# A change to a kernel

A Trainium2 kernel in raw Bass. Each change is traced through the code before it is run; then its result is given, and at the end why.

## The inputs

From the reference program:

~~~python
kernel_name = 'mk_flamingo_gated_d1_seqx_r4_f62d6f'
~~~

The reference program's inputs, by name, type and shape:

~~~text
x: float32 [16, 100, 512]
ctx_2048: float32 [16, 361, 512]
mask_BxS2_bf1: bool [16, 361]
g_xattn: float32 [1]
g_ffn: float32 [1]
L0_xattn_Wq: float32 [512, 512]
L0_xattn_Wk: float32 [512, 128]
L0_xattn_Wv: float32 [512, 128]
L0_xattn_Wo: float32 [512, 512]
L0_ffn_w_gate: float32 [2048, 512]
L0_ffn_w_up: float32 [2048, 512]
L0_ffn_w_down: float32 [512, 2048]
L0_ffn_ln_weight: float32 [2048]
~~~

## The kernel

This version passes the check below. Parts that the changes do not touch are left out, as marked.

~~~python
from contextlib import ExitStack
import concourse.bass as bass
from concourse import mybir
F32 = mybir.dt.float32
F32R = mybir.dt.float32r
BF16 = mybir.dt.bfloat16
U8 = mybir.dt.uint8
U16 = mybir.dt.uint16
ALU = mybir.AluOpType
ACT = mybir.ActivationFunctionType
AX_X = mybir.AxisListType.X
P = 128
B, SQ, D = 16, 100, 512
SK = 361
SKP = SK + 1
CT_BUFS = 3
G, HPG, DH = 4, 4, 32
H = G * HPG
HQ = HPG * SQ
C = D // P
CTW = C * SK + 1
F = 2048
FC = F // P
NJ = F // 512
T = B * SQ
NT, TAIL = T // P, T % P
KT = 121
KT_AT = [0, 120, 240]
KT_USED = [120, 120, 121]
UNITS = len(KT_AT) * G
PAIRS = H // 2
ROWS_S = 3 * DH + 5
ROWS = ROWS_S + 2
XG = 4
WCH = 3 * C
QCH = 1024
QN = WCH * F // QCH
MASKED = float(2 ** 100)
ROUND = float(1.5 * 2 ** 23)
MIDDLE = 2 ** 14
LN_EPS, Q_EPS, RMS_EPS = 1e-5, 1e-5, 1e-6
ABS_EARLY = 4
# ... lines 43 to 57 stand in the diff
    def at(offset, name, shape, dt):
        return nc.alloc_sbuf_tensor_at(name, shape, dt, offset=offset)
    def size(shape, dt):
# ... lines 61 to 64 left out
    def new(name, shape, dt):
        t = at(place[0], name, shape, dt)
        place[0] += size(shape, dt)
        return t
    def over(start, *specs):
        got = []
        for name, shape, dt in specs:
            got.append(at(start, name, shape, dt))
            start += size(shape, dt)
        return got, start
# ... lines 75 to 81 left out
    o_t = new("o_t", [P, HPG, T], F32)
    r_v = place[0]
    v_all = new("v_all", [KT, B, 3 * P], F32)
    r_c = place[0]
    ct = [new(f"ct{i}", [P, CTW], F32) for i in range(CT_BUFS)]
    cth0 = new("cth0", [P, CTW], F32R)
    ctl0 = new("ctl0", [P, CTW], F32R)
    wk_f = new("wk_f", [P, C, P], F32)
    wv_f = new("wv_f", [P, C, P], F32)
    wk_h = new("wk_h", [P, C, P], F32R)
    wk_l = new("wk_l", [P, C, P], F32R)
# ... lines 93 to 101 stand in the diff
    cth, ctl = [cth0, cth1], [ctl0, ctl1]
    end_a = place[0]
    (wq_f, wq_h, wq_l, xh1, abs_a0, abs_a1), e = over(
        r_w, ("wq_f", [P, C, D], F32), ("wq_h", [P, C, D], F32R), ("wq_l", [P, C, D], F32R),
        ("xh1", [P, C, HQ], F32R), ("abs_a0", [P, F], F32), ("abs_a1", [P, F], F32))
    assert e <= r_o
    (k_all,), e = over(r_w, ("k_all", [P, B, 2, SKP], F32R))
# ... lines 109 to 113 left out
    (xl0, xl1, xt0), e = over(r_v, ("xl0", [P, C, HQ], F32R), ("xl1", [P, C, HQ], F32R), ("xt0", [SQ, XG, D], F32))
    assert e <= r_c
    (xh0, xt1), r_x = over(r_p, ("xh0", [P, C, HQ], F32R), ("xt1", [SQ, XG, D], F32))
    assert r_x <= end_a
    xh, xl = [xh0, xh1], [xl0, xl1]
# ... lines 119 to 125 stand in the diff
    assert place[0] <= nc.sbuf_usable_end
    end_all = place[0]
    (aq_f,), e = over(r_x, ("aq_f", [ROWS, G, HQ], F32))
    (mask_u, mask_r), e = over(e, ("mask_u", [B, SK], U8), ("mask_r", [B, SK], F32R))
# ... lines 130 to 139 stand in the diff
        ("act1", [P, 512], F32), ("ident_b", [P, P], BF16))
    assert e <= r_c
    (h, z0, z1, yq, ob0, ob1, sq_junk), e = over(
        r_a, ("h", [P, F], F32), ("z0", [P, F], F32), ("z1", [P, F], F32), ("yq", [P, FC, P], BF16),
        ("ob0", [P, D], F32), ("ob1", [P, D], F32), ("sq_junk", [P, F // 2], F32))
    assert e <= end_all
# ... lines 146 to 167 left out
    q_scratch = nc.dram_tensor("q_scratch", [B, 2, P, HQ], F32, kind="Internal").ap()
    m_scratch = nc.dram_tensor("m_scratch", [B, SK], F32, kind="Internal").ap()
# ... lines 170 to 172 left out
    with ctx:
        def psum(name, shape):
            return ctx.enter_context(nc.psum_tensor(name, shape, F32))
        def sem(name):
            return ctx.enter_context(nc.semaphore(name))
        bank = [psum(f"bank{i}", [P, 512]) for i in range(4)]
        wide = [psum(f"wide{i}", [P, 2, 512]) for i in range(2)]
# ... lines 180 to 183 left out
        wo_in = sem("wo_in")
# ... lines 185 to 187 left out
        alibi_set = sem("alibi_set")
# ... lines 189 to 192 left out
        wo_high, wo_low = sem("wo_high"), sem("wo_low")
# ... lines 194 to 205 left out
        quant_loaded = [sem(f"quant_loaded{i}") for i in range(2)]
        quant_step, quant_done = sem("quant_step"), sem("quant_done")
        ct_in = [sem(f"ct_in{i}") for i in range(CT_BUFS)]
# ... lines 209 to 220 stand in the diff
        xb_in = [sem(f"xb_in{i}") for i in range(2)]
        oh_ready, ol_ready, wo_done = sem("oh_ready"), sem("ol_ready"), sem("wo_done")
# ... lines 223 to 234 left out
        def pairs_loop(eng, first, count, step):
            with eng.Fori(0, count // 2) as i:
                for j in range(2):
                    step(i * 2 + (first + j), (first + j) % 2, i + (first + j) // 2)
        def abs_buffer(n):
# ... lines 240 to 249 stand in the diff
            pairs_loop(eng, 3, 6, step)
            for t, rows in ((9, (P, P, P)), (10, (P, P, TAIL)), (11, (P, TAIL, 0)), (12, (TAIL, 0, 0))):
                step(t, t % 2, t // 2, *rows)
        block = ctx.enter_context(nc.Block())
        @block.sync
        def _(sp):
# ... lines 256 to 272 left out
            sp.dma_start(m_scratch, mask_r[:, :].bitcast(F32)).then_inc(mask_stored, 16)
            def store_q(s):
                sp.wait_ge(qh_ready, (s + 1) * HPG)
                sp.wait_ge(ql_ready, (s + 1) * HPG)
# ... lines 277 to 279 left out
            def load_ct(b):
# ... lines 281 to 283 left out
                sp.dma_start(ct[b % CT_BUFS][:, 0:C * SK], ctx_t[b].rearrange("(p c) s -> p (c s)", p=P)).then_inc(ct_in[b % CT_BUFS], 16)
            for s in range(B // XG):
                store_q(s)
                if s == 0:
# ... lines 288 to 346 stand in the diff
            def ffn_step(t, par, turn):
                load_xb(t + 2, par)
                store_out(t, par)
            pairs_loop(sp, 0, 10, ffn_step)
            load_xb(12, 0, TAIL)
# ... lines 352 to 357 left out
        def _(pool):
            def passed():
                pool.sem_inc(pool_passed, 1)
            def x_rstd(s, par, turn):
                pool.wait_ge(mv_done, (s + 1) * XG)
                passed()
                nc.gpsimd.tensor_scalar(var_eps[par][0:SQ, :], mv[par][0:SQ, 1:2 * XG:2], LN_EPS, None, ALU.add).then_inc(var_set, 1)
                pool.wait_ge(var_set, s + 1)
                nc.gpsimd.tensor_tensor(rstd[par][0:SQ, :], var_eps[par][0:SQ, :],
                                        minus_half[0:SQ, :].broadcast_to([SQ, XG]), ALU.pow).then_inc(rstd_set, 1)
# ... lines 368 to 372 left out
            pool.wait_ge(q_done, B // XG * HPG)
            def load_quant(n):
                nc.gpsimd.dma_start(quant_in[n % 2][:, :], w_ffn[n // 2, :, n % 2 * QCH:(n % 2 + 1) * QCH]).then_inc(quant_loaded[n % 2], 16)
            def quantise(n):
                buf = quant_in[n % 2][:, :]
                pool.wait_ge(quant_loaded[n % 2], (n // 2 + 1) * 16)
                nc.gpsimd.tensor_scalar(buf, buf, w_scale[:, n // 8:n // 8 + 1], ROUND, ALU.mult, ALU.add).then_inc(quant_step, 1)
                pool.wait_ge(quant_step, n * 2 + 1)
# ... lines 381 to 387 stand in the diff
                    load_quant(n + 2)
            load_quant(0)
            load_quant(1)
            for n in range(QN):
# ... lines 392 to 398 left out
            def o_low(t, rows=P):
                pool.wait_ge(oh_ready, t + 1)
                nc.gpsimd.tensor_tensor(ol[:, :, 0:rows], o_t[:, :, bass.ds(t * P, rows)], oh[:, :, 0:rows].bitcast(F32),
                                        ALU.subtract).then_inc(ol_ready, 1)
            def weigh(t, par, blocks, rows=P):
                for j in blocks:
# ... lines 405 to 408 left out
                    nc.gpsimd.tensor_tensor(z[par][0:rows, c], h[0:rows, c], lnw[0:rows, c], ALU.mult).then_inc(z_done, 1)
# ... lines 410 to 415 left out
            def keep_x1(t, par, turn, rows=P):
                pool.wait_ge(x1_ready, t + 1)
                if not (isinstance(t, int) and t < 2):
                    pool.wait_ge(out_stored[par], turn * 16)
# ... lines 420 to 436 left out
        def _(act):
            def copy_high(dst, src, scale=1.0):
                return nc.scalar.activation(dst, src, ACT.Identity, scale=scale)
# ... lines 440 to 468 left out
            copy_high(wk_h[:, :, :], wk_f[:, :, :]).then_inc(wk_high, 1)
# ... lines 470 to 483 left out
            def split_ctx(b):
# ... lines 485 to 487 left out
                copy_high(cth[b % 2][:, :], ct[b % CT_BUFS][:, :]).then_inc(cth_ready, 1)
            def ctx_step(b):
# ... lines 490 to 495 left out
                copy_high(v_all[:, b, :], bank[2 + b % 2][0:KT, 0:3 * P]).then_inc(v_ready, 1)
                act.wait_ge(k_done, b + 1)
                copy_high(k_all[:, b, 0, :], bank[b % 2][:, 0:SKP]).then_inc(kh_ready, 1)
# ... lines 499 to 502 left out
            load_abs(ABS_EARLY)
            split_ctx(0)
# ... lines 505 to 527 stand in the diff
                if not (isinstance(b, int) and b == 0):
                    act.wait_ge(o_ready, b)
                nc.scalar.activation(log_sum[:, :], sum_kept[:, :], ACT.Ln).then_inc(log_ready, 1)
            def inverse_sums(b):
                act.wait_ge(log_ready, b + 1)
                nc.scalar.activation(inv_sum[:, :], log_sum[:, :], ACT.Exp, scale=-1.0).then_inc(inv_ready, 1)
            def o_high(t, rows=P):
                if isinstance(t, int) and t < 2:
                    act.wait_ge(o_ready, 2 if t == 0 else B)
                if not (isinstance(t, int) and t == 0):
                    act.wait_ge(wo_done, t)
                copy_high(oh[:, :, 0:rows], o_t[:, :, bass.ds(t * P, rows)]).then_inc(oh_ready, 1)
            def xq_round(t, rows=P):
                act.wait_ge(scales_ready, t + 1)
                if not (isinstance(t, int) and t == 0):
                    act.wait_ge(xq_turned, t)
                nc.scalar.activation(xq_f[0:rows, :], xd[0:rows, :], ACT.Identity, bias=round_mid[0:rows],
                                     scale=f_s[0:rows]).then_inc(xq_rounded, 1)
            def xq_out(t, rows=P):
                act.wait_ge(xq_turned, t + 1)
# ... lines 548 to 579 stand in the diff
                if j == 0:
                    act.wait_ge(c_ready, t * 3 + 1)
                act.wait_ge(gu_done, t * NJ + (j + 1))
                if not (isinstance(t, int) and t == 0 and j < 2):
                    act.wait_ge(h_done, t * NJ + (j - 1))
                nc.scalar.activation(silu_g[j % 2][0:rows, :], wide[j % 2][0:rows, 0, :], ACT.Silu,
# ... lines 586 to 609 left out
            def ffn_step(t, par, turn, rows=P, ahead=P, ahead2=P):
                behind = not (isinstance(t, int) and t == 0)
# ... lines 612 to 634 left out
        def _(dve):
# ... lines 636 to 643 left out
            nc.vector.memset(ct[2][:, C * SK:CTW], 0.0).then_inc(pads_set, 1)
            def stats_x(s, par):
                if s > 0:
                    dve.wait_ge(x_in[par], 16 * ((s + 1) // 2))
                for k in range(XG):
                    if s == 0:
                        dve.wait_ge(x_first[k], 16)
                    nc.vector.bn_stats(bn6[par][0:SQ, 6 * k:6 * k + 6], xt[par][:, k, :]).then_inc(bn_done, 1)
                for k in range(XG):
                    dve.wait_ge(bn_done, XG * s + k + 1)
                    nc.vector.bn_aggr(mv[par][0:SQ, 2 * k:2 * k + 2], bn6[par][0:SQ, 6 * k:6 * k + 6]).then_inc(mv_done, 1)
            def norm_x(s, par):
                dve.wait_ge(rstd_set, s + 1)
                for k in range(XG):
                    nc.vector.tensor_scalar(xt[par][:, k, :], xt[par][:, k, :], mv[par][0:SQ, 2 * k:2 * k + 1],
                                            rstd[par][0:SQ, k:k + 1], ALU.subtract, ALU.mult).then_inc(xn_ready, 1)
            def x_low(s):
                for c in range(C):
                    dve.wait_ge(xh_ready, s * C + c + 1)
                    nc.vector.tensor_tensor(xl[s % 2][:, c, :], bank[c][:, 0:HQ], xh[s % 2][:, c, :].bitcast(F32), ALU.subtract).then_inc(xl_ready, 1)
            def q_low(s, heads):
                for h in heads:
                    dve.wait_ge(qh_ready, s * HPG + h + 1)
                    nc.vector.scalar_tensor_tensor(
                        out=qhl[s % 2][:, :, 1, h * SQ:(h + 1) * SQ], in0=bank4[h][:, 0:HQ].rearrange("p (b q) -> p b q", b=XG),
                        scalar=float(DH) ** -0.5, in1=qhl[s % 2][:, :, 0, h * SQ:(h + 1) * SQ].bitcast(F32),
                        op0=ALU.mult, op1=ALU.subtract).then_inc(ql_ready, 1)
            def constant_rows():
                for i in range(3):
                    nc.vector.tensor_copy(qs[i][96:101, :, :], aq_f[96:101, :, :]).then_inc(alibi_set, 1)
                    nc.vector.tensor_copy(ks[i][96:103, :, :], ak_f[96:103, :, :]).then_inc(alibi_set, 1)
            stats_x(0, 0)
            norm_x(0, 0)
            dve.wait_ge(wq_high, 1)
            nc.vector.tensor_tensor(wq_l[:, :, :], wq_f[:, :, :], wq_h[:, :, :].bitcast(F32), ALU.subtract).then_inc(wq_low, 1)
# ... lines 679 to 682 left out
            nc.vector.tensor_scalar(mask_r[:, :], mask_u[:, :], -1.0, MASKED, ALU.add, ALU.mult).then_inc(mask_set, 1)
            dve.wait_ge(wk_high, 1)
            nc.vector.tensor_tensor(wk_l[:, :, :], wk_f[:, :, :], wk_h[:, :, :].bitcast(F32), ALU.subtract).then_inc(wk_low, 1)
# ... lines 686 to 694 left out
            def ctx_low(b):
                dve.wait_ge(cth_ready, b + 1)
                nc.vector.tensor_tensor(ctl[b % 2][:, :], ct[b % CT_BUFS][:, :], cth[b % 2][:, :].bitcast(F32), ALU.subtract).then_inc(ctl_ready, 1)
            def ctx_step(b):
# ... lines 699 to 701 left out
                nc.vector.tensor_tensor(k_all[:, b, 1, :], bank[b % 2][:, 0:SKP], k_all[:, b, 0, :].bitcast(F32), ALU.subtract).then_inc(kl_ready, 1)
            def weight_sums():
                dve.wait_ge(abs_done, WCH)
                nc.vector.tensor_reduce(w_sum, w_abs.rearrange("p (m c) -> p m c", m=3), AX_X, ALU.add).then_inc(wstat, 1)
            def weight_scales():
                dve.wait_ge(w_total, 1)
                nc.vector.tensor_scalar(w_mean, wide[1][:, 1, 0:3], 1.0 / (D * F), Q_EPS, ALU.mult, ALU.max).then_inc(wstat, 1)
                dve.wait_ge(wstat, 2)
                nc.vector.reciprocal(w_scale, w_mean).then_inc(w_scale_set, 1)
                nc.vector.tensor_scalar(w_g, w_mean[:, 0:1], 1.0 / 127.0, None, ALU.mult).then_inc(wstat, 1)
                nc.vector.tensor_scalar(w_u, w_mean[:, 1:2], 1.0 / 127.0, None, ALU.mult).then_inc(wstat, 1)
                dve.wait_ge(gate_done, 1)
# ... lines 714 to 720 stand in the diff
                if b == 1:
                    constant_rows()
                if b == SCORES_STEP - 2:
                    weight_sums()
                if b == SCORES_STEP - 1:
                    weight_scales()
# ... lines 727 to 744 stand in the diff
                    dve.wait_ge(inv_ready, b + 1)
                    nc.vector.tensor_tensor(log_sum[:, :], sum_kept[:, :], inv_sum[:, :], ALU.mult).then_inc(newton_step, 1)
                elif step == 1:
                    dve.wait_ge(newton_step, b * 2 + 1)
                    nc.vector.scalar_tensor_tensor(out=log_sum[:, :], in0=log_sum[:, :], scalar=2.0, in1=inv_sum[:, :],
                                                   op0=ALU.subtract, op1=ALU.mult).then_inc(newton_step, 1)
                else:
                    dve.wait_ge(newton_step, b * 2 + 2)
# ... lines 753 to 770 stand in the diff
                dve.wait_ge(xb_in[par], turn * 16 + 16)
                if not (isinstance(t, int) and t < 2):
                    dve.wait_ge(x1_kept, t - 1)
                product = wide[0][:, 0, :] if isinstance(t, int) and t == 0 else bank[0][:, :]
                nc.vector.scalar_tensor_tensor(out=x1[par][r, :], in0=product[r, :], scalar=gate_t[r, 0:1], in1=xb[par][r, :],
                                               op0=ALU.mult, op1=ALU.add).then_inc(x1_ready, 1)
# ... lines 777 to 783 left out
            def center(t, par, rows=P):
# ... lines 785 to 788 left out
                nc.vector.tensor_scalar(xd[r, :], x1[par][r, :], f_mv[r, 0:1], None, ALU.subtract).then_inc(xd_ready, 1)
            def xd_largest(t, rows=P):
                r = slice(0, rows)
                dve.wait_ge(xd_ready, t + 1)
                nc.vector.tensor_reduce(f_am[r], xd[r, :], AX_X, ALU.max, apply_absolute_value=True).then_inc(scale_step, 1)
            def xq_scales(t, par, rows=P):
# ... lines 795 to 797 left out
                nc.vector.tensor_scalar(f_amc[r], f_am[r], f_rstd[r], Q_EPS, ALU.mult, ALU.max).then_inc(scale_step, 1)
                dve.wait_ge(scale_step, t * 3 + 2)
                nc.vector.reciprocal(f_inv[r], f_amc[r]).then_inc(scale_step, 1)
                nc.vector.tensor_scalar(f_cg[par][r], f_amc[r], w_g[r], None, ALU.mult).then_inc(c_ready, 1)
                dve.wait_ge(scale_step, t * 3 + 3)
                nc.vector.tensor_scalar(f_s[r], f_inv[r], f_rstd[r], 127.0, ALU.mult, ALU.mult).then_inc(scales_ready, 1)
# ... lines 804 to 827 left out
            def h_scales(t, par, rows=P):
# ... lines 829 to 831 left out
                nc.vector.tensor_scalar(f_f[r], f_r[r], f_c[par][r], None, ALU.mult).then_inc(rms_step, 1)
                dve.wait_ge(rms_step, n + 2)
                nc.vector.tensor_scalar(f_ym[r], f_zm[r], f_f[r], Q_EPS, ALU.mult, ALU.max).then_inc(rms_step, 1)
                dve.wait_ge(rms_step, n + 3)
                nc.vector.reciprocal(f_yi[r], f_ym[r]).then_inc(rms_step, 1)
                nc.vector.tensor_scalar(f_dq[par][r], f_ym[r], w_dg[r], None, ALU.mult).then_inc(dq_ready, 1)
                dve.wait_ge(rms_step, n + 4)
                nc.vector.tensor_scalar(f_qs[par][r], f_yi[r], f_f[r], 127.0, ALU.mult, ALU.mult).then_inc(qs_ready, 1)
            def second_sublayer(t, par, rows=P):
# ... lines 841 to 843 left out
                nc.vector.scalar_tensor_tensor(out=ob[par][r, :], in0=bank[1][r, :], scalar=f_dq[par][r], in1=ob[par][r, :],
                                               op0=ALU.mult, op1=ALU.add).then_inc(out_ready, 1)
            def ffn_step(t, par, turn, rows=P, ahead=P, ahead2=P):
# ... lines 847 to 861 left out
                largest(t, par, 1, rows)
                mean_square(t, par, rows)
# ... lines 864 to 871 stand in the diff
            x1_mean_var(0)
            center(0, 0)
# ... lines 874 to 880 stand in the diff
            second_sublayer(12, 0, TAIL)
        @block.tensor
        def _(pe):
            def three_pass(dst, pairs):
                last = len(pairs) * 3 - 1
                n = 0
                for (ah, al), (bh, bl) in pairs:
                    for a, b in ((ah, bh), (al, bh), (ah, bl)):
                        mm = nc.tensor.matmul(dst, a, b, start=(n == 0), stop=(n == last))
                        n += 1
                return mm
            def turn_x(s):
                for c in range(C):
                    for k in range(XG):
# ... lines 895 to 898 left out
                        mm = nc.tensor.transpose(bank[c][:, k * SQ:(k + 1) * SQ], xt[s % 2][:, k, c * P:(c + 1) * P], ident[0:SQ, 0:SQ])
                    mm.then_inc(xt_done, 1)
            def project_q(s, heads):
# ... lines 902 to 904 left out
                for h in heads:
                    if s > 0:
                        pe.wait_ge(ql_ready, HPG * (s - 1) + h + 1)
# ... lines 908 to 917 left out
            def ctx_step(b):
                tile = ct[b % CT_BUFS]
                pe.wait_ge(ct_in[b % CT_BUFS], 16 * (b // CT_BUFS + 1))
                if b >= 2:
                    pe.wait_ge(v_ready, b - 1)
                for kt, k0 in enumerate(KT_AT):
                    for c in range(C):
                        mm = nc.tensor.matmul(bank[2 + b % 2][0:KT, kt * P:(kt + 1) * P], tile[:, c * SK + k0:c * SK + k0 + KT],
                                              wv_f[:, c, :], start=(c == 0), stop=(c == C - 1))
                mm.then_inc(v_done, 1)
# ... lines 928 to 930 left out
                three_pass(bank[b % 2][:, 0:SKP], [((wk_h[:, c, :], wk_l[:, c, :]),
                                                    (cth[b % 2][:, c * SK:c * SK + SKP], ctl[b % 2][:, c * SK:c * SK + SKP]))
                                                   for c in range(C)]).then_inc(k_done, 1)
            def weight_totals():
# ... lines 935 to 1007 stand in the diff
                ctx_step(b)
                if b == SCORES_STEP - 1:
# ... lines 1010 to 1021 stand in the diff
                    pe.wait_ge(wo_low, 1)
                    pe.wait_ge(s_maxed, B * PAIRS)
                else:
                    pe.wait_ge(x1_ready, t)
                dst = wide[0][:, 0, :] if isinstance(t, int) and t == 0 else bank[0][:, :]
                three_pass(dst[0:rows, :], [((oh[:, h, 0:rows], ol[:, h, 0:rows]), (wo_h[:, h, :], wo_l[:, h, :]))
                                                for h in range(HPG)]).then_inc(wo_done, 1)
            def turn_xq(t, rows=P):
# ... lines 1030 to 1033 left out
                if isinstance(t, int) and t == 0:
                    pe.wait_ge(nm_ready, B)
                    pe.wait_ge(ident_set, 1)
                low = xq_f[:, :].bitcast(BF16)
                for c in range(C):
                    mm = nc.tensor.transpose(dst[:, c * P:c * P + rows], low[0:rows, 2 * c * P:2 * (c + 1) * P:2], ident_b[0:rows, 0:rows])
                mm.then_inc(xq_turned, 1)
            def gate_up(t, blocks, rows=P):
                for j in blocks:
                    if j == 0:
                        pe.wait_ge(xq_ready, t + 1)
                    if not (isinstance(t, int) and t == 0 and j < 2):
                        pe.wait_ge(h_done, t * NJ + (j - 1))
                    for m in range(2):
                        for c in range(C):
                            mm = nc.tensor.matmul(wide[j % 2][0:rows, m, :], xq[:, c, 0:rows],
                                                  w_q[:, m * C + c, 512 * j:512 * j + 512], start=(c == 0), stop=(c == C - 1))
                    mm.then_inc(gu_done, 1)
            def turn_y(t, par, n, rows=P):
# ... lines 1053 to 1055 left out
                for k in range(8):
                    f0 = 2 * (8 * n + k) * P
                    mm = nc.tensor.transpose(dst[:, k * P:k * P + rows], low[0:rows, f0:f0 + 2 * P:2], ident_b[0:rows, 0:rows])
                mm.then_inc(y_turned, 1)
            def down(t, n, rows=P):
# ... lines 1061 to 1063 left out
                for k in range(8 * n, 8 * n + 8):
                    mm = nc.tensor.matmul(bank[1][0:rows, :], yq[:, k, 0:rows], w_q[:, 2 * C + k // 4, (k % 4) * D:(k % 4 + 1) * D],
                                          start=(k == 0), stop=(k == FC - 1))
                if n == 1:
# ... lines 1068 to 1075 stand in the diff
                gate_up(t, (2,), rows)
                if behind:
                    turn_y(t - 1, 1 - par, 0)
                gate_up(t, (3,), rows)
                if behind:
                    turn_y(t - 1, 1 - par, 1)
                    down(t - 1, 0)
                if ahead:
# ... lines 1084 to 1096 stand in the diff
            down(12, 0, TAIL)
            down(12, 1, TAIL)
def _constants():
# ... lines 1100 to 1110 left out
    return rows_q.reshape(5, G, HQ), rows_k.reshape(7, G, SKP), np.eye(P, dtype=np.float32)
def kernel(x, ctx_2048, mask_BxS2_bf1, g_xattn, g_ffn, L0_xattn_Wq, L0_xattn_Wk, L0_xattn_Wv, L0_xattn_Wo,
# ... lines 1113 to 1121 left out
    gate_up = [np.asarray(w).T.reshape(C, P, F) for w in (L0_ffn_w_gate, L0_ffn_w_up)]
# ... lines 1123 to 1141 left out
~~~

## The check

Each version is built for the chip and then run in the instruction-level simulator with its race detector on. The run must end, and the outputs must be finite and agree with the reference within bounds. A version can fail by a data race, a semaphore race, a deadlock, NaN or inf, wrong values, a read of memory that it has not written, or a refusal by the build. The simulator fills memory that was never written with NaN and refuses most reads of bytes that still belong to an earlier tile.

## Change 1, to the kernel above

~~~diff
--- before.py
+++ after.py
@@ -43,15 +43,21 @@
 ABS_STEP = 1
 SCORES_STEP = 12
 SCORES_EACH = PAIRS // (B - SCORES_STEP)
-QK_STEPS = [6, 9, 11]
+QK_STEPS = {6: 0, 9: 1, 11: 3}
+SLOTS = 4
+LATE_SLOT = 2
+STEPS = B + 2
 STORED_K = 2 * SKP * 4
 QUANT_BYTES = QCH * 2
-OLD_PAIRS = 3
-NORMALISE_BEHIND = [1, 2, 3]
-BEHIND = {0: [("s", 1)], 1: [("v", 2)], 2: [("s", 2)],
-          3: [("t", 0), ("t", 1)], 4: [("t", 2), ("t", 3)], 5: [("t", 4), ("t", 5), ("v", 0), ("t", 6)],
-          6: [("t", 7), ("s", 0), ("t", 8)], 7: [("t", 9), ("v", 1), ("t", 10), ("t", 11)]}
-UNITS_OLD = sum(kind == "t" for u in range(OLD_PAIRS) for kind, _ in BEHIND[u])
+NORMALISE_BEHIND = {3: (0, 1), 5: (2,)}
+BEHIND = {0: [("t", 2, 4), ("t", 2, 5), ("pv", 2, 0), ("turn", 1, 0), ("t", 2, 6), ("t", 2, 7)],
+          1: [("t", 2, 8)],
+          2: [("t", 2, 9), ("t", 2, 10)],
+          3: [("t", 2, 11), ("pv", 2, 1)],
+          4: [("t", 1, 0)],
+          5: [("t", 1, 1), ("t", 1, 2), ("pv", 2, 2)],
+          6: [("t", 1, 3)],
+          7: []}
 def flamingo_block(nc, x, ctx_t, mask, gates, wq, wk, wv, wo, w_ffn, ln_w, alibi_q, alibi_k, eye, out):
     base = (nc.sbuf_base + 31) // 32 * 32
     place = [base]
@@ -93,9 +99,9 @@
     r_i = place[0]
     quant_in = [new(f"quant_in{i}", [P, QCH], F32) for i in range(2)]
     r_a = place[0]
-    qs = [new(f"qs{i}", [ROWS, G, HQ], F32R) for i in range(3)]
-    ks = [new(f"ks{i}", [ROWS, G, SKP], F32R) for i in range(3)]
-    v_slot = [new(f"v_slot{i}", [KT, 3 * P], F32) for i in range(3)]
+    (qs_late, ks_late), r_wo = over(r_c, ("qs_late", [ROWS, G, HQ], F32R), ("ks_late", [ROWS, G, SKP], F32R))
+    qs = [qs_late if i == LATE_SLOT else new(f"qs{i}", [ROWS, G, HQ], F32R) for i in range(SLOTS)]
+    ks = [ks_late if i == LATE_SLOT else new(f"ks{i}", [ROWS, G, SKP], F32R) for i in range(SLOTS)]
     r_p = place[0]
     p_t = new("p_t", [KT, UNITS, HQ], F32)
     (cth1, ctl1), e = over(r_p, ("cth1", [P, CTW], F32R), ("ctl1", [P, CTW], F32R))
@@ -119,7 +125,7 @@
     xt = [xt0, xt1]
     nm_q = new("nm_q", [SQ, 2 * H], F32R)
     nm_t = new("nm_t", [2 * H, SQ], F32R)
-    row_max = new("row_max", [SQ, H], F32)
+    row_max = [new(f"row_max{i}", [SQ, H], F32) for i in range(2)]
     inv_sum = new("inv_sum", [P, HQ], F32)
     sum_kept = new("sum_kept", [P, HQ], F32)
     log_sum = new("log_sum", [P, HQ], F32)
@@ -130,10 +136,12 @@
     assert e <= end_all
     (ak_f,), e = over(r_i, ("ak_f", [ROWS, G, SKP], F32))
     assert e <= r_a
-    (wo_f, wo_h, wo_l, lnw, oh, ol), e = over(
-        r_c, ("wo_f", [P, HPG, D], F32), ("wo_h", [P, HPG, D], F32R), ("wo_l", [P, HPG, D], F32R),
-        ("lnw", [P, F], F32), ("oh", [P, HPG, P], F32R), ("ol", [P, HPG, P], F32R))
+    (wo_f, wo_h, wo_l), e = over(
+        r_wo, ("wo_f", [P, HPG, D], F32), ("wo_h", [P, HPG, D], F32R), ("wo_l", [P, HPG, D], F32R))
     assert e <= r_i
+    (oh, ol), e = over(r_wo, ("oh", [P, HPG, P], F32R), ("ol", [P, HPG, P], F32R))
+    (lnw,), e = over(r_c, ("lnw", [P, F], F32))
+    assert e <= r_wo
     (xb0, xb1, x1_0, x1_1, xd, xq_f, xq, act0, act1, ident_b), e = over(
         r_v, ("xb0", [P, D], F32), ("xb1", [P, D], F32), ("x1_0", [P, D], F32), ("x1_1", [P, D], F32),
         ("xd", [P, D], F32), ("xq_f", [P, D], F32), ("xq", [P, C, P], BF16), ("act0", [P, 512], F32),
@@ -209,12 +217,11 @@
         cth_ready, ctl_ready = sem("cth_ready"), sem("ctl_ready")
         k_done, v_done, v_ready = sem("k_done"), sem("v_done"), sem("v_ready")
         kh_ready, kl_ready = sem("kh_ready"), sem("kl_ready")
-        qk_in = [sem(f"qk_in{i}") for i in range(3)]
-        v_in = [sem(f"v_in{i}") for i in range(3)]
+        qk_in = [sem(f"qk_in{i}") for i in range(SLOTS)]
         s_done, s_maxed = sem("s_done"), sem("s_maxed")
         nm_split, nm_turned, nm_ready, nm_in = sem("nm_split"), sem("nm_turned"), sem("nm_ready"), sem("nm_in")
         st_done, exp_done = sem("st_done"), sem("exp_done")
-        pv_value, pv_done, o_ready = sem("pv_value"), sem("pv_done"), sem("o_ready")
+        pv_done, o_ready = sem("pv_done"), sem("o_ready")
         log_ready, inv_ready, newton_step = sem("log_ready"), sem("inv_ready"), sem("newton_step")
         o_copied = sem("o_copied")
         lnw_in = sem("lnw_in")
@@ -240,10 +247,8 @@
             return n % 2 if n < ABS_EARLY else 2 + n % 2
         def abs_count(n):
             return (n if n < ABS_EARLY else n - ABS_EARLY) // 2 + 1
-        def triples_loop(eng, first, count, step):
-            with eng.Fori(0, count // 3) as i:
-                for j in range(3):
-                    step(i * 3 + (first + j), (first + j) % 3, i + (first + j) // 3)
+        def qk_count(b):
+            return 96 * (b // SLOTS + 1) + (48 if b % SLOTS == LATE_SLOT else 0)
         def ffn_steps(eng, step):
             for t in range(3):
                 step(t, t % 2, t // 2)
@@ -288,59 +293,55 @@
                     sp.wait_ge(pads_set, 1)
                 if s < CT_BUFS:
                     load_ct(s)
-            def load_qk(b, slot):
-                q, n = q_scratch[bass.ds(b, 1)], "o t (d g) n -> (o t d) g n"
+            def load_qk(b):
+                slot = b % SLOTS
+                q, n = q_scratch[b:b + 1], "o t (d g) n -> (o t d) g n"
                 for rows, src in ((qs[slot][0:2 * DH], q), (qs[slot][2 * DH:3 * DH], q[:, 0:1])):
                     sp.dma_start(rows.bitcast(F32), src.rearrange(n, g=G)).then_inc(qk_in[slot], 16)
                 for third, part in enumerate((0, 0, 1)):
                     sp.dma_start(ks[slot][DH * third:DH * (third + 1)].bitcast(F32),
-                                 k_all[:, bass.ds(b, 1), part, :].rearrange("p o n -> p (o n)").bitcast(F32)).then_inc(qk_in[slot], 16)
+                                 k_all[:, b, part, :].bitcast(F32)).then_inc(qk_in[slot], 16)
                 sp.dma_start(ks[slot][100:101, :, 0:SK].bitcast(F32),
-                             m_scratch[bass.ds(b, 1)].rearrange("(o g) n -> o g n", g=1).broadcast_to([1, G, SK])).then_inc(qk_in[slot], 16)
-            def load_v(b, slot):
-                sp.dma_start(v_slot[slot][:, :], v_all[:, bass.ds(b, 1), :].rearrange("p o n -> p (o n)")).then_inc(v_in[slot], 16)
+                             m_scratch[b:b + 1].rearrange("(o g) n -> o g n", g=1).broadcast_to([1, G, SK])).then_inc(qk_in[slot], 16)
             for b in range(B):
                 if b + CT_BUFS < B:
                     load_ct(b + CT_BUFS)
                 if b in QK_STEPS:
-                    i = QK_STEPS.index(b)
+                    i = QK_STEPS[b]
                     if i == 0:
                         sp.wait_ge(mask_stored, 16)
                         sp.wait_ge(alibi_set, 6)
                         for k in range(2):
                             sp.wait_ge(q_stored[k], 16 * (B // 2))
                     sp.wait_ge(kl_ready, i + 1)
-                    sp.wait_ge(v_ready, i + 1)
-                    load_qk(i, i)
-                    load_v(i, i)
+                    load_qk(i)
             sp.wait_ge(kl_ready, B)
-            sp.wait_ge(v_ready, B)
+            for rows, to, start in (((96, 101), qs_late, qs[0]), ((96, 100), ks_late, ks[0]), ((101, 103), ks_late, ks[0])):
+                sp.dma_start(to[rows[0]:rows[1]].bitcast(F32), start[rows[0]:rows[1]].bitcast(F32)).then_inc(qk_in[LATE_SLOT], 16)
+            load_qk(LATE_SLOT)
             sp.dma_start(wo_f[:, :, :], wo).then_inc(wo_in, 16)
-            sp.dma_start(lnw[:, :], ln_w.rearrange("(a n) -> a n", a=1).broadcast_to([P, F])).then_inc(lnw_in, 16)
-            def store_max(b, slot):
+            def store_max(b):
                 sp.wait_ge(nm_ready, b + 1)
                 for part in range(2):
-                    sp.dma_start(qs[slot][ROWS_S + part:ROWS_S + part + 1, :, :].bitcast(F32).rearrange("p g (h q) -> p (g h) q", h=HPG),
+                    sp.dma_start(qs[b % SLOTS][ROWS_S + part:ROWS_S + part + 1, :, :].bitcast(F32).rearrange("p g (h q) -> p (g h) q", h=HPG),
                                  nm_t[H * part:H * part + H, :].bitcast(F32)).then_inc(nm_in, 16)
-            def attention_step(b, slot, turn):
-                store_max(b - 1, (slot + 2) % 3)
-                if not (isinstance(b, int) and (b == 1 or b + 1 >= B)):
+            def attention_step(b):
+                store_max(b - 1)
+                if 2 <= b < B - 2:
                     sp.wait_ge(st_done, (b - 1) * UNITS)
-                    load_qk(b + 1, (slot + 1) % 3)
-                    sp.wait_ge(pv_done, (b - 1) * 3)
-                    load_v(b + 1, (slot + 1) % 3)
-            attention_step(1, 1, 0)
-            triples_loop(sp, 2, 12, attention_step)
-            for b in range(14, B):
-                attention_step(b, b % 3, b // 3)
-            sp.wait_ge(v_in[(B - 1) % 3], 16 * ((B - 1) // 3 + 1))
+                    load_qk(b + 2)
             def load_xb(t, par, rows=P):
                 if not (isinstance(t, int) and t < 2):
                     sp.wait_ge(x1_ready, t - 1)
                 sp.dma_start(xb[par][0:rows, :], x_rows[bass.ds(t * P, rows)]).then_inc(xb_in[par], 16)
-            load_xb(0, 0)
-            load_xb(1, 1)
-            attention_step(B, B % 3, B // 3)
+            for b in range(1, B + 1):
+                attention_step(b)
+                if b == 14:
+                    sp.wait_ge(pv_done, 36)
+                    load_xb(0, 0)
+                    load_xb(1, 1)
+            sp.wait_ge(st_done, (B - 1) * UNITS)
+            sp.dma_start(lnw[:, :], ln_w.rearrange("(a n) -> a n", a=1).broadcast_to([P, F])).then_inc(lnw_in, 16)
             def store_out(t, par, rows=P):
                 sp.wait_ge(out_ready, t + 1)
                 sp.dma_start(out_rows[bass.ds(t * P, rows)], ob[par][0:rows, :]).then_inc(out_stored[par], 16)
@@ -381,7 +382,7 @@
                 nc.gpsimd.tensor_scalar(buf, buf, ROUND + 1.0, ROUND - 1.0, ALU.min, ALU.max).then_inc(quant_step, 1)
                 pool.wait_ge(quant_step, n * 2 + 2)
                 b = min((QUANT_BYTES * (n + 1) - 1) // STORED_K, B - 1)
-                pool.wait_ge(qk_in[b % 3], 96 * (b // 3 + 1))
+                pool.wait_ge(qk_in[b % SLOTS], qk_count(b))
                 nc.gpsimd.tensor_scalar(w_q[:, n // 2, n % 2 * QCH:(n % 2 + 1) * QCH], buf, -ROUND, 1.0, ALU.add, ALU.mult).then_inc(quant_done, 1)
                 if n + 2 < QN:
                     pool.wait_ge(quant_done, n + 1)
@@ -505,23 +506,23 @@
             act.wait_ge(q_done, B // XG * HPG)
             for b in range(B):
                 ctx_step(b)
-            def exps(b, units, first=False):
+            def exps(b, *units):
                 for j in units:
                     act.wait_ge(st_done, b * UNITS + (j + 1))
-                    if j % G == 0 and not first:
+                    if j % G == 0 and b > 0:
                         act.wait_ge(pv_done, b * 3 - (2 - j // G))
                     nc.scalar.activation(p_t[:, j, :], bank[j % 2][0:KT, 0:HQ], ACT.Exp).then_inc(exp_done, 1)
-            def turned_max(b, first=False):
+            def turned_max(b):
                 act.wait_ge(nm_turned, b + 1)
-                if not first:
+                if b > 0:
                     act.wait_ge(nm_in, b * 32)
                 copy_high(nm_t[:, :], wide[1][0:2 * H, 0, 400:400 + SQ]).then_inc(nm_ready, 1)
             def keep_pv(b):
                 act.wait_ge(pv_done, b * 3 + 3)
-                if not (isinstance(b, int) and b == 0):
+                if b > 0:
                     act.wait_ge(newton_step, b * 2 - 1)
                 nc.scalar.activation(sum_kept[:, :], bank[3][:, 0:HQ], ACT.Identity).then_inc(o_copied, 1)
-                nc.scalar.activation(o_t[:, :, bass.ds(b * SQ, SQ)], bank[2][:, 0:HQ].rearrange("p (h q) -> p h q", h=HPG),
+                nc.scalar.activation(o_t[:, :, b * SQ:(b + 1) * SQ], bank[2][:, 0:HQ].rearrange("p (h q) -> p h q", h=HPG),
                                      ACT.Identity).then_inc(o_copied, 1)
             def log_sums(b):
                 act.wait_ge(o_copied, b * 2 + 1)
@@ -548,32 +549,36 @@
                 turned = (wide[1][:, 0, :] if isinstance(t, int) and t == 0 else bank[2][:, :]).bitcast(U16)
                 nc.scalar.activation(xq[:, :, 0:rows], turned[:, 0:C * P].rearrange("p (c n) -> p c n", c=C)[:, :, 0:rows],
                                      ACT.Identity, bias=minus_mid).then_inc(xq_ready, 1)
-            late, early = range(UNITS - UNITS_OLD, UNITS), range(UNITS - UNITS_OLD)
-            turned_max(0, first=True)
-            exps(0, early, first=True)
-            turned_max(1)
-            exps(0, late, first=True)
-            keep_pv(0)
-            exps(1, early)
-            act.wait_ge(wo_in, 16)
-            copy_high(wo_h[:, :, :], wo_f[:, :, :]).then_inc(wo_high, 1)
             def attention_step(b):
-                turned_max(b - 1)
-                exps(b - 2, late)
-                log_sums(b - 3)
-                inverse_sums(b - 3)
-                keep_pv(b - 2)
-                exps(b - 1, early)
-            with act.Fori(3, B) as b:
+                if b >= 2:
+                    exps(b - 2, 4, 5)
+                if b >= 3:
+                    log_sums(b - 3)
+                    inverse_sums(b - 3)
+                if b <= B:
+                    turned_max(b - 1)
+                if b == B + 1:
+                    xq_round(0)
+                if b >= 2:
+                    exps(b - 2, 6, 7)
+                if b == B + 1:
+                    xq_out(0)
+                if b >= 2:
+                    exps(b - 2, 8, 9, 10, 11)
+                if b <= B:
+                    exps(b - 1, 0, 1, 2)
+                if b >= 2:
+                    keep_pv(b - 2)
+                if b <= B:
+                    exps(b - 1, 3)
+            for b in range(1, STEPS):
                 attention_step(b)
-            o_high(0)
-            attention_step(B)
-            exps(B - 1, late)
-            log_sums(B - 2)
-            inverse_sums(B - 2)
-            xq_round(0)
-            xq_out(0)
-            keep_pv(B - 1)
+                if b == 3:
+                    act.wait_ge(wo_in, 16)
+                    copy_high(wo_h[:, :, :], wo_f[:, :, :]).then_inc(wo_high, 1)
+                if b == B - 2:
+                    act.wait_ge(wo_low, 1)
+                    o_high(0)
             log_sums(B - 1)
             inverse_sums(B - 1)
             def silu(t, par, j, rows=P):
@@ -714,7 +719,7 @@
                 nc.vector.tensor_scalar(w_dg, w_mean[:, 2:3], gate_t[:, 1:2], 1.0 / 127.0, ALU.mult, ALU.mult).then_inc(wstat, 1)
             def largest_scores(b, u):
                 dve.wait_ge(s_done, b * PAIRS + (u + 1))
-                nc.vector.tensor_reduce(row_max[:, 2 * u:2 * u + 2], wide[u % 2][0:SQ, :, 0:SK], AX_X, ALU.max).then_inc(s_maxed, 1)
+                nc.vector.tensor_reduce(row_max[b % 2][:, 2 * u:2 * u + 2], wide[u % 2][0:SQ, :, 0:SK], AX_X, ALU.max).then_inc(s_maxed, 1)
             ctx_low(0)
             for b in range(B):
                 ctx_step(b)
@@ -727,18 +732,13 @@
                 if b >= SCORES_STEP:
                     for u in range(SCORES_EACH):
                         largest_scores(0, (b - SCORES_STEP) * SCORES_EACH + u)
-            def maxima(b, among=()):
-                for u in range(PAIRS):
-                    largest_scores(b, u)
-                    if u in among:
-                        normalise(b - 3, among.index(u))
-            def split_max(b, first=False):
+            def split_max(b):
                 dve.wait_ge(s_maxed, b * PAIRS + PAIRS)
-                if not first:
+                if b > 0:
                     dve.wait_ge(nm_turned, b)
-                nc.vector.tensor_scalar(nm_q[:, 0:H], row_max[:, :], -1.0, None, ALU.mult).then_inc(nm_split, 1)
+                nc.vector.tensor_scalar(nm_q[:, 0:H], row_max[b % 2][:, :], -1.0, None, ALU.mult).then_inc(nm_split, 1)
                 dve.wait_ge(nm_split, b * 2 + 1)
-                nc.vector.scalar_tensor_tensor(out=nm_q[:, H:2 * H], in0=row_max[:, :], scalar=-1.0,
+                nc.vector.scalar_tensor_tensor(out=nm_q[:, H:2 * H], in0=row_max[b % 2][:, :], scalar=-1.0,
                                                in1=nm_q[:, 0:H].bitcast(F32), op0=ALU.mult, op1=ALU.subtract).then_inc(nm_split, 1)
             def normalise(b, step):
                 if step == 0:
@@ -753,18 +753,17 @@
                     o = o_t[:, :, bass.ds(b * SQ, SQ)]
                     nc.vector.scalar_tensor_tensor(out=o, in0=o, scalar=-1.0, in1=log_sum[:, :].rearrange("p (h q) -> p h q", h=HPG),
                                                    op0=ALU.mult, op1=ALU.mult).then_inc(o_ready, 1)
-            split_max(0, first=True)
-            maxima(1)
-            split_max(1)
-            def attention_step(b):
-                maxima(b, NORMALISE_BEHIND if not (isinstance(b, int) and b < 3) else ())
+            split_max(0)
+            for b in range(1, B):
+                for u in range(PAIRS):
+                    largest_scores(b, u)
+                    if b >= 3:
+                        for step in NORMALISE_BEHIND.get(u, ()):
+                            normalise(b - 3, step)
                 split_max(b)
-            attention_step(2)
-            attention_step(3)
-            dve.wait_ge(wo_high, 1)
-            nc.vector.tensor_tensor(wo_l[:, :, :], wo_f[:, :, :], wo_h[:, :, :].bitcast(F32), ALU.subtract).then_inc(wo_low, 1)
-            with dve.Fori(4, B) as b:
-                attention_step(b)
+                if b == 4:
+                    dve.wait_ge(wo_high, 1)
+                    nc.vector.tensor_tensor(wo_l[:, :, :], wo_f[:, :, :], wo_h[:, :, :].bitcast(F32), ALU.subtract).then_inc(wo_low, 1)
             def residual(t, par, turn, rows=P):
                 r = slice(0, rows)
                 dve.wait_ge(wo_done, t + 1)
@@ -864,8 +863,6 @@
                 if not (isinstance(t, int) and t == 0):
                     second_sublayer(t - 1, 1 - par)
                 h_scales(t, par, rows)
-            for step in range(3):
-                normalise(B - 3, step)
             residual(0, 0, 0)
             x1_stats(0, 0)
             nc.vector.tensor_copy(ident_b[:, :], ident[:, :]).then_inc(ident_set, 1)
@@ -874,7 +871,7 @@
             xd_largest(0)
             xq_scales(0, 0)
             h_factors(0, 0)
-            for b in (B - 2, B - 1):
+            for b in range(B - 3, B):
                 for step in range(3):
                     normalise(b, step)
             ffn_steps(dve, ffn_step)
@@ -935,73 +932,56 @@
                 pe.wait_ge(wstat, 1)
                 pe.wait_ge(ql_ready, B // XG * HPG)
                 nc.tensor.matmul(wide[1][:, 1, 0:3], ones_all[:, :], w_sum, start=True, stop=True).then_inc(w_total, 1)
-            def scores(b, slot, turn, u, first):
+            def scores(b, u):
                 if u == 0:
-                    pe.wait_ge(qk_in[slot], turn * 96 + 96)
-                if first and u == 1:
+                    pe.wait_ge(qk_in[b % SLOTS], qk_count(b))
+                if b == 0 and u == 1:
                     pe.wait_ge(w_scale_set, 1)
-                if not (first and u < 2):
+                if b > 0 or u > 1:
                     pe.wait_ge(s_maxed, b * PAIRS + (u - 1))
-                if u == 1 and not first:
+                if b > 0 and u == 1:
                     pe.wait_ge(nm_ready, b)
                 for k in range(2):
                     g, h = divmod(2 * u + k, HPG)
-                    mm = nc.tensor.matmul(wide[u % 2][0:SQ, k, 0:SKP], qs[slot][0:ROWS_S, g, h * SQ:(h + 1) * SQ],
-                                          ks[slot][0:ROWS_S, g, :], start=True, stop=True)
+                    mm = nc.tensor.matmul(wide[u % 2][0:SQ, k, 0:SKP], qs[b % SLOTS][0:ROWS_S, g, h * SQ:(h + 1) * SQ],
+                                          ks[b % SLOTS][0:ROWS_S, g, :], start=True, stop=True)
                 mm.then_inc(s_done, 1)
-            def scores_t(b, slot, j, first):
+            def scores_t(b, j):
                 kt, g = divmod(j, G)
                 if j == 0:
                     pe.wait_ge(nm_in, b * 32 + 32)
-                    if first:
+                    if b == 0:
                         pe.wait_ge(v_ready, B)
                         pe.wait_ge(kl_ready, B)
-                if not (first and j < 2):
+                if b > 0 or j > 1:
                     pe.wait_ge(exp_done, b * UNITS + (j - 1))
-                nc.tensor.matmul(bank[j % 2][0:KT, 0:HQ], ks[slot][:, g, KT_AT[kt]:KT_AT[kt] + KT], qs[slot][:, g, :],
+                nc.tensor.matmul(bank[j % 2][0:KT, 0:HQ], ks[b % SLOTS][:, g, KT_AT[kt]:KT_AT[kt] + KT], qs[b % SLOTS][:, g, :],
                                  start=True, stop=True).then_inc(st_done, 1)
-            def values(b, slot, kt, turn, first):
+            def values_and_sums(b, kt):
                 n = KT_USED[kt]
                 pe.wait_ge(exp_done, b * UNITS + G * (kt + 1))
-                if kt == 0:
-                    pe.wait_ge(v_in[slot], turn * 16 + 16)
-                    if not first:
-                        pe.wait_ge(o_copied, b * 2)
+                if kt == 0 and b > 0:
+                    pe.wait_ge(o_copied, b * 2)
                 for g in range(G):
-                    mm = nc.tensor.matmul(bank[2][32 * g:32 * g + 32, 0:HQ],
-                                          v_slot[slot][0:n, kt * P + DH * g:kt * P + DH * (g + 1)],
-                                          p_t[0:n, kt * G + g, :], start=(kt == 0), stop=(kt == 2), tile_position=(0, 32 * g))
-                mm.then_inc(pv_value, 1)
-            def sums(b, kt):
-                n = KT_USED[kt]
+                    nc.tensor.matmul(bank[2][32 * g:32 * g + 32, 0:HQ], v_all[0:n, b, kt * P + DH * g:kt * P + DH * (g + 1)],
+                                     p_t[0:n, kt * G + g, :], start=(kt == 0), stop=(kt == 2), tile_position=(0, 32 * g))
                 for g in range(G):
                     mm = nc.tensor.matmul(bank[3][32 * g:32 * g + 32, 0:HQ], ones_keys[0:n, :], p_t[0:n, kt * G + g, :],
                                           start=(kt == 0), stop=(kt == 2), tile_position=(0, 32 * g))
                 mm.then_inc(pv_done, 1)
-            def turn_maxima(b, first=False):
+            def turn_maxima(b):
                 pe.wait_ge(nm_split, b * 2 + 2)
-                if not first:
-                    pe.wait_ge(nm_ready, b)
                 nc.tensor.transpose(wide[1][0:2 * H, 0, 400:400 + SQ], nm_q[:, :].bitcast(F32), ident[0:SQ, 0:SQ]).then_inc(nm_turned, 1)
-            def behind(b, slot, turn, u):
-                old = 2 if u < OLD_PAIRS else 1
-                if isinstance(b, int) and not 0 <= b - old < B:
-                    return
-                first = isinstance(b, int) and b == old
-                slot_before = (slot - old) % 3
-                turn_before = turn - (1 if slot < old else 0)
-                for kind, n in BEHIND[u]:
+            def behind(b, u):
+                for kind, old, n in BEHIND[u]:
+                    if not 0 <= b - old < B:
+                        continue
                     if kind == "t":
-                        scores_t(b - old, slot_before, n, first)
-                    elif kind == "v":
-                        values(b - old, slot_before, n, turn_before, first)
+                        scores_t(b - old, n)
+                    elif kind == "pv":
+                        values_and_sums(b - old, n)
                     else:
-                        sums(b - old, n)
-            def attention_step(b, slot, turn):
-                for u in range(PAIRS):
-                    scores(b, slot, turn, u, isinstance(b, int) and b == 0)
-                    behind(b, slot, turn, u)
-                turn_maxima(b, isinstance(b, int) and b == 0)
+                        turn_maxima(b - old)
             pe.wait_ge(wk_low, 1)
             pe.wait_ge(pads_set, 1)
             for b in range(B):
@@ -1010,12 +990,11 @@
                     weight_totals()
                 if b >= SCORES_STEP:
                     for u in range(SCORES_EACH):
-                        scores(0, 0, 0, (b - SCORES_STEP) * SCORES_EACH + u, True)
-            turn_maxima(0, True)
-            for b in range(1, 3):
-                attention_step(b, b, 0)
-            triples_loop(pe, 3, 12, attention_step)
-            attention_step(15, 0, 5)
+                        scores(0, (b - SCORES_STEP) * SCORES_EACH + u)
+            for b in range(1, B):
+                for u in range(PAIRS):
+                    scores(b, u)
+                    behind(b, u)
             def attention_out(t, rows=P):
                 pe.wait_ge(ol_ready, t + 1)
                 if isinstance(t, int) and t == 0:
@@ -1068,8 +1047,9 @@
                     mm.then_inc(down_done, 1)
             def ffn_step(t, par, turn, rows=P, ahead=P, ahead2=P):
                 behind = not (isinstance(t, int) and t == 0)
-                gate_up(t, (0, 1), rows)
-                if not behind:
+                if behind:
+                    gate_up(t, (0, 1), rows)
+                else:
                     pe.wait_ge(exp_done, B * UNITS)
                 if ahead:
                     attention_out(t + 1, ahead)
@@ -1084,13 +1064,25 @@
                     turn_xq(t + 1, ahead)
                 if behind:
                     down(t - 1, 1)
+            behind(B, 0)
             attention_out(0)
-            for u in range(PAIRS):
-                behind(B, B % 3, B // 3, u)
+            for u in range(1, PAIRS):
+                behind(B, u)
+            pe.wait_ge(quant_done, QN)
+            scores_t(B - 1, 4)
+            scores_t(B - 1, 5)
+            values_and_sums(B - 1, 0)
+            scores_t(B - 1, 6)
+            scores_t(B - 1, 7)
             turn_xq(0)
-            for u in range(OLD_PAIRS):
-                behind(B + 1, (B + 1) % 3, (B + 1) // 3, u)
-            pe.wait_ge(quant_done, QN)
+            scores_t(B - 1, 8)
+            scores_t(B - 1, 9)
+            values_and_sums(B - 1, 1)
+            gate_up(0, (0,))
+            scores_t(B - 1, 10)
+            scores_t(B - 1, 11)
+            gate_up(0, (1,))
+            values_and_sums(B - 1, 2)
             ffn_steps(pe, ffn_step)
             turn_y(12, 0, 0, TAIL)
             turn_y(12, 0, 1, TAIL)
~~~

### Trace

1. Hunks in diff order.
 - Constants: `QK_STEPS` becomes a dict {6:0, 9:1, 11:3}; `SLOTS = 4`, `LATE_SLOT = 2`; new `BEHIND` and `NORMALISE_BEHIND`.
 - Layout: `qs_late`/`ks_late` are laid over `r_c`; `qs`/`ks` lists have 4 entries; `v_slot` goes. `row_max` becomes a pair; `wo_*`, `oh`, `ol` move to `r_wo`, and `lnw` moves to the start of `r_c`.
 - Semaphores: `qk_in` has 4 entries; `v_in` and `pv_value` go; `qk_count` is added.
 - SP: three early `load_qk` calls, a late copy of constant rows plus `load_qk(2)`, unrolled attention steps, `load_xb` after `pv_done` 36, `lnw` last.
 - Pool: the quantiser waits `qk_count(b)`.
 - ACT: unrolled steps, `exps` in groups, `o_high(0)` at b = 14.
 - DVE: unrolled maxima, `row_max[b % 2]`, normalisation of b-3 spread behind pairs.
 - PE: scores, values and turns unrolled; values read from `v_all`; a new tail with `gate_up(0, ...)` interleaved.

2. Layout in bytes. `qs` is 4*400*4 = 6400 and `ks` is 4*362*4 = 5792, so the late pair covers r_c+0..12191. Each `ct` is 1445*4 = 5780, placed at 5792 with 32-byte rounding: ct0 at 0, ct1 at 5792, ct2 at 11584. So `qs_late` covers all of ct0 and the first 608 bytes of ct1. `ks_late` covers the rest of ct1 and the first 608 bytes of ct2. `wo_*` takes 3*8192 from 12192 and ends at 36768. `r_i` is r_c + 3*5792 + 2*5792 + 4*2048 = 37152, so `assert e <= r_i` holds. `lnw` needs 8192 <= 12192. The resident slots number three as before, `v_slot` frees 4608 and `row_max` adds 64, so total space shrinks.

3. `aq_f` begins 14592 above `r_p` and ends at 20992, which is 1792 beyond `p_t` (19200). It can cover the small tensors after `end_a`. Does the second `row_max` collide? `row_max[1]` is written from b = 1 of attention, after DVE's own wait for `wstat` 2 in `weight_scales`, which covers the earlier read of `aq_f` by `constant_rows`. That suspicion closes.

4. Who writes the constant rows of each slot? The diff does not touch `constant_rows`:
 `for i in range(3): nc.vector.tensor_copy(qs[i][96:101, :, :], aq_f[96:101, :, :])` and the same for `ks[i][96:103]`.
 Before, entries 0, 1, 2 were the three resident slots. Now `qs = [qs_late if i == LATE_SLOT else new(...)]`, so i = 2 is `qs_late`/`ks_late`, and slot 3 is never visited. The count remains 6, so `sp.wait_ge(alibi_set, 6)` is met.

5. When does i = 2 run? DVE calls it under `if b == 1:` inside `for b in range(B): ctx_step(b)`. The context tiles are live then. SP at b = 0 issues `load_ct(3)`, writing `ct[0][:, 0:C * SK]` on all 128 partitions, and at b = 1 `load_ct(4)` into ct1. The DVE writes cover partitions 96..100 of r_c+0..6399 and 96..102 of r_c+6400..12191, bytes of all three `ct` tiles.

6. Can anything order the DVE write against these accesses? The DMA of `load_ct(3)` signals `ct_in[0]` at 32. DVE sees a load only through `dve.wait_ge(cth_ready, b + 1)` in `ctx_low(b)`; knowledge of load 3 needs `cth_ready` 4. The part of the DVE loop between `ctx_step` and `constant_rows` is left out, and so are the waits in `load_ct`. On the DVE's side, though, the wait for `cth_ready` 4 is in `ctx_low(3)`. DVE's `ctx_step(b)` runs at most one context ahead, so at b = 1 DVE has not come to that wait. In the other direction, SP's next `alibi_set` wait is at b = 6, after `load_ct(3)` and `load_ct(4)` were issued. Neither side waits for the other.

7. A second pair of accesses: PE's `ctx_step(2)` waits `ct_in[2]` >= 16 and `v_ready` >= 1, then reads `tile[:, c * SK + k0:...]` of ct2. Its first 608 bytes, columns 0..151, lie under `ks_late`. DVE writes there at partitions 96..102 during its b = 1, and no printed wait of PE is on `alibi_set` or of DVE on `v_done` 3. The Trainium skill's architecture overview states that engines run independently and meet only at semaphores, with unsynchronised access to the same memory a hazard. This is a write against a DMA write and a PE read that nothing printed orders.

8. Does the late reload repair it? After `kl_ready` B, SP copies rows 96..100 from `qs[0]` into `qs_late`, and rows 96..99 and 101..102 from `ks[0]`. That serves slot 2 and shows slot 2 needs no early write. `qk_count(2)` = 96 + 48 = 144 fits 3 + 6 DMAs of 16. The context tiles were hit earlier, so contexts 1 to 4 may carry alibi bits in K and V.

9. Slot 3 further on. `load_qk(3)` at b = 11 writes `qs[3]` rows 0..95 and `ks[3]` rows 0..95 and row 100 (0:SK). `store_max(3)` adds `qs` rows 101..102. Rows 96..100 of `qs[3]` and 96..99, 101..102 of `ks[3]` have no writer. `scores(3, 0)` reads `qs[b % SLOTS][0:ROWS_S]`, that is rows 0..100, so it reads unwritten or older bytes. This is certain too, but comes after the whole context phase.

10. Remaining places. Reloading slot (b+2)%4 after `st_done` (b-1)*12: at b = 2 it loads batch 4 into slot 0 after batch 0's twelve transposed scores; batch 0's `scores` also preceded them. Closed. `row_max[b % 2]` for b+1 is the other buffer and b+2 follows `split_max(b)` on DVE, whose first instruction is awaited through `nm_split`; the second is awaited by `nm_turned`, required by `split_max(b+1)`. Closed. `turn_maxima` lost its `nm_ready` wait, but `scores(b, 1)` waits `nm_ready` >= b. For turn b-1 in `behind(b, 0)`, the preceding turn b-2 needs `nm_ready` b-1, which PE met in `scores(b-1, 1)`. Closed. `load_xb` overwrites the start of `v_all` after `pv_done` 36, meaning batches 0..11 (1536 bytes each, 18432) are read; the ten tiles total 5*2048 + 2048 + 1024 + 2*2048 + 256 = 17664, below that. Closed.

11. Weighing. Two faults follow from one unchanged loop. The first met is the DVE write through `qs_late`/`ks_late` into live context tiles at b = 1, unordered with the reload of ct0 and with PE's reads of ct2. The unwritten constant rows of slot 3 come much later. The forecast is a data race in the context phase. The remaining doubt is whether the left-out waits hide the overlap, in which case unwritten reads or wrong values would show first.

Verdict before the run: it fails with a data race (chance of passing: 3 in 100).

### Result

The version failed with a data race.

~~~text
RaceCondition: Single-core race (core 0)
WRITE(qs_late_67) without proper synchronization with prior op WRITE(ct0_56) that updates ct_in0 to 32, but this WRITE only waited on ct_in0 >= 16. The prior op is SDMA packets on HWDGE queue of SP (qSPDynamicHW) engines 0,1,2,3,4,5,6,7,8,9,10,11,12,13,14,15 (#41 on engine 0).
Prior Instruction I-186 :  SP DMACopy wait:S[ctl_ready]>=1 out=[dt.float32@ct0_56_set:[[1445, 128], [1, 1444]]] in=[dt.float32@ctx_t_set+554496:[[1444, 128], [1, 1444]]] queue=qSPDynamicHW mode=Copy oob_is_err=True cce_op=AluOpType.bypass single_packet=False ant_dge_precooked=True  update:S[ct_in0]+=16
Current Instruction I-2408 : DVE TensorCopy out=[dt.float32r@qs_late_67_set+153600:[[1600, 5], [1, 1600]]] in=[dt.float32@aq_f_101_set+153600:[[1600, 5], [1, 1600]]]  update:S[alibi_set]++1
~~~

## Trying a fix

Steps 4 to 6 found this fault. Current I-2408 is `constant_rows` at i = 2, writing `qs_late_67`; prior I-186 is SP's `ct0_56` reload, raising `ct_in0` to 32, while DVE's knowledge stops at 16. Step 9's missing slot 3 rows need the same loop corrected.

~~~diff
--- before.py
+++ after.py
@@ -675,5 +675,5 @@
                         op0=ALU.mult, op1=ALU.subtract).then_inc(ql_ready, 1)
             def constant_rows():
-                for i in range(3):
+                for i in [slot for slot in range(SLOTS) if slot != LATE_SLOT]:
                     nc.vector.tensor_copy(qs[i][96:101, :, :], aq_f[96:101, :, :]).then_inc(alibi_set, 1)
                     nc.vector.tensor_copy(ks[i][96:103, :, :], ak_f[96:103, :, :]).then_inc(alibi_set, 1)
~~~

The early copies now reach slots 0, 1 and 3, which are resident; SP's three late copies still fill slot 2 from slot 0. There are still six increments, so `alibi_set` 6 holds, and no space is added. Slot 3 is written at the addresses the third resident slot had within its region. The remaining risk is a second fault in the late slot's 144 count, the overlays or the new tail, hidden until now by the early stop. Chance of passing: 83 in 100.

The patched version read memory that it had not written, or went out of bounds.

~~~text
RuntimeError: Attempt to read data for sbuf tensor ks_late_68 (id: 25) accessed memory that's potentially conflicting with
  - ct1_57 (line 65, 
~~~

### A second try, on top of the first

The first fault is gone and one it hid shows. The message, cut after `ct1_57 (line 65, `, refuses a read of `ks_late_68`. The read is likely `scores(2, 0)`: it takes `ks_late` rows 0..100 and all 362 columns. Row 100 skips both late copies, (96, 100) and (101, 103), and `load_qk` fills only `0:SK`, so column 361 has no writer. For g = 0 it lies at r_c + 6400 + 1444 = 7844, inside `ct1`. Resident slots get it from `constant_rows`. The repair must supply that column without racing the mask DMA. Copying all of row 100 keeps three copies and 48, but needs two waits: `qk_in[0]` at 96 before reading `ks[0]` row 100, and `qk_in[LATE_SLOT]` at 48 before `load_qk` overwrites `0:SK`.

~~~diff
--- before.py
+++ after.py
@@ -317,6 +317,8 @@
                     load_qk(i)
             sp.wait_ge(kl_ready, B)
-            for rows, to, start in (((96, 101), qs_late, qs[0]), ((96, 100), ks_late, ks[0]), ((101, 103), ks_late, ks[0])):
+            sp.wait_ge(qk_in[0], 96)
+            for rows, to, start in (((96, 101), qs_late, qs[0]), ((96, 100), ks_late, ks[0]), ((100, 103), ks_late, ks[0])):
                 sp.dma_start(to[rows[0]:rows[1]].bitcast(F32), start[rows[0]:rows[1]].bitcast(F32)).then_inc(qk_in[LATE_SLOT], 16)
+            sp.wait_ge(qk_in[LATE_SLOT], 48)
             load_qk(LATE_SLOT)
             sp.dma_start(wo_f[:, :, :], wo).then_inc(wo_in, 16)
~~~

Every column of `ks_late` rows 0..100 now has a writer, and rows 101 and 102 keep theirs. Both waits count DMAs already issued by SP, so neither can deadlock; later increments of both semaphores are issued after the waits, and `qk_count(2)` stays 144. The second wait also finishes the read of `ks[0]` before `load_qk(4)` rewrites row 100. What remains is a third fault in the overlays or the new tail, which no run has reached. Chance of passing: 83 in 100.

The patched version passed the check.

The run confirms that the two patches together pass; it is not known from a chip. They cure both faults and keep the late slot. The words "needs two waits" are false: `kl_ready` B follows DVE's first `s_done` waits, and PE had waited for `qk_in[0]` 96, so the first adds no order. The second makes `load_qk(2)` wait for all three copies; copying only column 361 was another place, untested.

## Why change 1 failed

Before the change `qs2` and `ks2` had their own bytes after `r_a`, and that protected the unchanged loop. The rule is that accesses to the same SBUF bytes by different engines, or by a DMA and a compute engine, must be ordered, in this kernel through semaphores, when at least one of them writes; the Trainium skill's architecture overview calls unsynchronised access to the same memory a real hazard.

A chip would be harmed: if the load lands first, alibi values replace part of context 3 before its K and V products. Not run.

The second fault follows another rule, one that the simulator enforces for most reads: each byte that an operand reads has to be written through the tensor that now owns it. A late slot takes over every row and column that its readers name, even one like column 361, whose result `largest_scores` leaves out with `0:SK`. `scores_t` ends at column 360, so by the printed code this second fault would not change the outputs on a chip; writing that column serves the check alone. Filling it by a copy of the whole row puts two DMAs on the bytes of `0:SK`. SP's issue order does not order their writes, either within one ring or across engines, so a completion wait has to stand between them.

The trace in hindsight. Steps 4 to 6 decided it: the first message confirms their pair and settles step 6, which rested partly on the left-out waits of `load_ct`. Step 6 is wrong that code between `ctx_step` and `constant_rows` is left out: the hunk ends with `ctx_step(b)` at line 720, and `if b == 1:` follows directly. What is left out there is lines 699 to 701, inside `ctx_step`.

Step 8 is overstated in "contexts 1 to 4 may carry alibi bits". DVE's `ctx_step(1)` subtracts `k_all[:, b, 0, :]`, which ACT writes after `k_done` 2, and PE has by then finished reading `ct1`. Context 1 is therefore spared, given the left-out `kh_ready` wait. Step 8 also overstates that the late reload "serves slot 2": it left column 361 of `ks_late` row 100 without a writer, as the first try's run showed.

Step 7's pair on `ct2` was not tested alone. Step 9's unfilled constant rows of slot 3 are real by the printed code, though no run stopped on them. The patched version does not have that fault, because its loop includes slot 3.

To carry over. When one entry of a buffer list is moved onto memory that another phase still uses, check every unchanged loop that indexes the list by fixed numbers. Ask both whether it now writes the shared bytes too early and whether a newly added entry is left unfilled. Then check that the late fill covers every row and column that the readers name.
